# A change to a kernel

A Trainium2 kernel in Tile for eight cores. Each change is traced through the code before it is run; then its result is given, and at the end why.

## The inputs

From the reference program:

~~~python
kernel_name = 'mk_prb_d1_jaxref_r4_582514'
~~~

The reference program's inputs, by name, type and shape, before any split over the cores:

~~~text
L0_attn_x: bfloat16 [4, 1024, 256]
L0_attn_miu_x: bfloat16 [1, 1, 256]
L0_attn_lam: bfloat16 [5, 1, 1, 256]
L0_attn_A: bfloat16 [256, 160]
L0_attn_Bp: bfloat16 [5, 32, 256]
L0_attn_td_miu: bfloat16 [1, 1, 256]
L0_attn_tdA: bfloat16 [256, 64]
L0_attn_tdB: bfloat16 [64, 256]
L0_attn_u: bfloat16 [4, 64]
L0_attn_Wk: bfloat16 [256, 256]
L0_attn_Wv: bfloat16 [256, 256]
L0_attn_Wr: bfloat16 [256, 256]
L0_attn_Wo: bfloat16 [256, 256]
L0_attn_Wg1: bfloat16 [256, 160]
L0_attn_Wg2: bfloat16 [160, 256]
L0_attn_gamma: bfloat16 [256]
L0_attn_beta: bfloat16 [256]
L0_ffn_Wr: bfloat16 [256, 8]
L0_ffn_br: bfloat16 [8]
L0_ffn_W1: bfloat16 [8, 256, 512]
L0_ffn_b1: bfloat16 [8, 512]
L0_ffn_W2: bfloat16 [8, 512, 256]
L0_ffn_b2: bfloat16 [8, 256]
~~~

## The kernel

This version passes the check below. Parts that the changes do not touch are left out, as marked.

~~~python
import numpy as np
import ml_dtypes
from concourse import bass, mybir
from concourse.libnrt import (
    PhysicalAddress,
    get_dma_mask_from_physical,
    logical_to_physical_core_id,
)
BF = mybir.dt.bfloat16
F32 = mybir.dt.float32
U8 = mybir.dt.uint8
AF = mybir.ActivationFunctionType
OP = mybir.AluOpType
AX = mybir.AxisListType
C, H, E, NT = 256, 512, 8, 512
NTYPE = 8
# ... lines 17 to 49 left out
def kernel(tc, ins, outs):
# ... lines 51 to 80 left out
    pid = nc.tensor.partition_id()
    x2d = ins["L0_attn_x"][:].rearrange("b t c -> (b t) c")
# ... lines 83 to 86 left out
    with sb as P, pq as Q, po as PO, pf as PF:
        x_own = P.tile([128, 4, C], BF, name="x_own")
        x_l = P.tile([128, 5, C], BF, name="x_l")
        ca = P.tile([128, 168], BF, name="ca")
        cb = P.tile([128, 1760], BF, name="cb")
        idt = ca[:, 0:128]
# ... lines 93 to 96 left out
        iot = cb[:, 1152:1664].bitcast(mybir.dt.float16)
        msk = cb[:, 1664:1760].bitcast(U8).rearrange("p (a b) -> p a b", b=32)
        def lrows(first, p, s):
            return bass.AP(x2d.tensor, x2d.offset + first * C, [[C, p], [819 * C, s], [1, C]])
# ... lines 101 to 114 stand in the diff
            )
            nc.sync.dma_start(out=ca[:], in_=d_ca[r, :, :])
        prmA = P.tile([12, 128], BF, name="prmA")
        prmB = P.tile([6, 128], BF, name="prmB")
        a_w = P.tile([128, 2, 160], BF, name="a_w")
        bpz = P.tile([128, 4, C], BF, name="bpz")
        nc.vector.memset(bpz[:].rearrange("p a b -> p (a b)").bitcast(F32), 0.0)
        bp4 = P.tile([32, C], BF, name="bp4")
        def rowsp(ap):
            return ap.rearrange("(a p) -> a p", p=128)
        nc.gpsimd.dma_start(
            out=prmA[10:12, :], in_=ins["L0_attn_miu_x"][:].rearrange("a b (k p) -> (a b k) p", p=128)
        )
        nc.gpsimd.dma_start(
            out=prmA[0:10, :], in_=ins["L0_attn_lam"][:].rearrange("s a b (k p) -> (s a b k) p", p=128)
        )
        nc.gpsimd.dma_start(out=a_w[:], in_=ins["L0_attn_A"][:].rearrange("(k p) n -> p k n", p=128))
# ... lines 132 to 142 left out
        def wload(n):
            wraw[n] = P.tile([128, 2, C], BF, name="raw" + n)
            nc.sync.dma_start(
                out=wraw[n][:], in_=ins["L0_attn_" + n][:].rearrange("(k p) n -> p k n", p=128)
# ... lines 147 to 150 left out
        nc.sync.dma_start(out=tda[:], in_=ins["L0_attn_tdA"][:].rearrange("(k p) n -> p k n", p=128))
        brb = P.tile([128, E], BF, name="brb")
        nc.sync.dma_start(out=brb[:], in_=ins["L0_ffn_br"][:].unsqueeze(0).to_broadcast([128, E]))
        nc.sync.dma_start(out=cb[:], in_=d_cb[:])
        tdb = P.tile([65, C], BF, name="tdb")
        nc.sync.dma_start(out=tdb[0:64, :], in_=ins["L0_attn_tdB"][:])
        nc.sync.dma_start(
            out=tdb[64:65, :], in_=ins["L0_attn_td_miu"][:].rearrange("a b c -> (a b) c")
        )
# ... lines 160 to 168 stand in the diff
                in_=ins["L0_ffn_W1"][e : e + 2].rearrange("e (k p) h -> p e k h", p=128),
            )
        w1load(2)
        w1load(0)
        wg1 = P.tile([128, 2, 160], BF, name="wg1")
        nc.sync.dma_start(out=wg1[:], in_=ins["L0_attn_Wg1"][:].rearrange("(k p) n -> p k n", p=128))
        wg2a = P.tile([128, C], BF, name="wg2a")
# ... lines 176 to 184 stand in the diff
        nc.sync.dma_start(out=b2[:], in_=ins["L0_ffn_b2"][:])
        for e in (2, 0, 4, 6):
            nc.sync.dma_start(
                out=w2[:, e : e + 2],
                in_=ins["L0_ffn_W2"][e : e + 2].rearrange("e (k p) d -> p e k d", p=128),
            )
        epsr = P.tile([128, 2], F32, name="epsr")
        nc.vector.memset(epsr[:, 0:1], 1e-5)
# ... lines 193 to 200 stand in the diff
        nc.gpsimd.memset(a_full[:].rearrange("p a b c -> p (a b c)").bitcast(F32), 0.0)
        a32 = P.tile([128, 2, 8, 32], BF, name="a32")
        nc.gpsimd.memset(a32[:].rearrange("p a b c -> p (a b c)").bitcast(F32), 0.0)
        s0b = P.tile([128, 2, 64], BF, name="s0b")
        nc.vector.memset(s0b[:], 0.0)
        hw = P.tile([65, 512], BF, name="hw")
        nc.gpsimd.memset(hw[64:65, :], 1.0)
        def one():
            return Q.tile([128, 512], F32, name="one", tag="one")
        def fone():
            return PF.tile([128, 512], F32, name="fone", tag="f")
        st = P.tile([128, 9, 6], F32, name="st")
        mv = P.tile([128, 9, 2], F32, name="mv")
        nc.vector.memset(mv[:], 1.0)
        rs = P.tile([128, 9], F32, name="rs")
        rows = [106, 105, 105, 105, 105, 128, 128, 128, 128]
        xn_l = P.tile([128, 5, C], BF, name="xn_l")
        xn_o = P.tile([128, 4, C], BF, name="xn_o")
        def xin(i):
            return x_l[: rows[i], i, :] if i < 5 else x_own[:, i - 5, :]
        def stats(lo, hi):
            for i in range(lo, hi):
                nc.vector.bn_stats(st[: rows[i], i, :], xin(i))
                nc.vector.bn_aggr(mv[: rows[i], i, :], st[: rows[i], i, :])
            nc.scalar.activation(
                rs[:, lo:hi], mv[:, lo:hi, 1], AF.Abs_reciprocal_sqrt, bias=epsr[:, 0:1]
# ... lines 227 to 230 left out
        nc.scalar.activation(junk[:, 0:1], rs[0:1, 8:9], AF.Tanh)
        for i in range(5):
            nc.vector.tensor_scalar(
# ... lines 234 to 241 stand in the diff
        nc.tensor.transpose(pt[:, 0:12], prmA[:], idt[0:12, 0:12])
        nc.scalar.copy(pcA[:], pt[:, 0:12])
        om = P.tile([128, 2], F32, name="om")
        nc.scalar.activation(om[:], pcA[:, 10:12], AF.Copy, bias=1.0, scale=-1.0)
        a1 = P.tile([128, 2, 160], BF, name="a1")
        a2 = P.tile([128, 2, 160], BF, name="a2")
        for ct in range(2):
            nc.scalar.activation(a1[:, ct], a_w[:, ct], AF.Copy, scale=om[:, ct : ct + 1])
            nc.scalar.activation(a2[:, ct], a_w[:, ct], AF.Copy, scale=pcA[:, 10 + ct : 11 + ct])
        xrT = P.tile([128, 2, 512], BF, name="xrT")
        t = Q.tile([128, 2, 512], BF, name="tr", tag="one")
        for ct in range(2):
            for i in range(4):
                nc.tensor.transpose(
                    t[:, ct, i * 128 : i * 128 + 128], x_own[:, i, ct * 128 : ct * 128 + 128], idt
                )
        nc.scalar.copy(xrT[:], t[:])
        def wtrans(n, eng):
            t = PF.tile([128, 2, C], BF, name="wt", tag="f")
            for it in range(2):
                for ot in range(2):
                    nc.tensor.transpose(
                        t[:, it, ot * 128 : ot * 128 + 128],
                        wraw[n][:, ot, it * 128 : it * 128 + 128],
                        idt,
                    )
            o = P.tile([128, 2, C], BF, name="T" + n)
            eng(o[:], t[:])
            return o
        wkT = wtrans("Wk", nc.scalar.copy)
        wvT = wtrans("Wv", nc.scalar.copy)
        xlT = P.tile([128, 2, 5, 106], BF, name="xlT")
        for ct in range(2):
            t = Q.tile([128, 5, 106], BF, name="tl", tag="one")
            for s in range(5):
                r = rows[s]
# ... lines 278 to 289 stand in the diff
                dyn[:, 0:10].rearrange("p (s a) -> p s a", a=2),
# ... lines 291 to 298 stand in the diff
        for ct in range(2):
            for i in range(4):
                nc.tensor.transpose(
                    t[:, ct, i * 128 : i * 128 + 128], xn_o[:, i, ct * 128 : ct * 128 + 128], idt
                )
        nc.vector.tensor_copy(xnT[:, 0, 2:514], t[:, 0])
        nc.scalar.copy(xnT[:, 1, 2:514], t[:, 1])
        for ct in range(2):
            nc.vector.tensor_scalar(
                xnT[:, ct, 1:2], xlT[:, ct, 0, 105:106], dyn[:, 10:11], None, OP.mult
            )
        baT = P.tile([128, 2, 512], BF, name="baT")
        nc.vector.tensor_tensor(baT[:], xnT[:, :, 1:513], xnT[:, :, 2:514], OP.subtract)
# ... lines 312 to 319 stand in the diff
                dst,
                lhsT=(a2 if second else a1)[:, ct, 32 * j : 32 * j + 32],
                rhs=xlT[:, ct, s, 0:104] if second else xlT[:, ct, s, 1:105],
                start=(k == 0),
                stop=(k == 3),
            )
        for j in range(5):
# ... lines 327 to 340 stand in the diff
        cs = P.tile([128, 8], F32, name="cs")
        lg = P.tile(B48, F32, name="lgs")
        l2 = P.tile(B48, F32, name="l2")
        mx = P.tile([128, 4], F32, name="mx")
        oh = P.tile(B48, BF, name="oh")
        ol = P.tile(B48, BF, name="ol")
        ex = P.tile(B48, F32, name="ex")
        sm = P.tile([128, 4], F32, name="sm")
# ... lines 349 to 354 stand in the diff
        def route_a():
            t = PF.tile([128, 5, 8], F32, name="lg", tag="f")
            for i in range(4):
# ... lines 358 to 362 left out
            for ct in range(2):
                nc.tensor.matmul(t[:, 4], lhsT=ones[:], rhs=wr8[:, ct], start=(ct == 0), stop=(ct == 1))
            nc.vector.tensor_copy(cs[:], t[:, 4])
            nc.vector.tensor_tensor(
                l2[:], mv[:, 5:9, 0:1].to_broadcast(B48), cs[:].unsqueeze(1).to_broadcast(B48), OP.mult
            )
            nc.vector.tensor_tensor(lg[:], t[:, 0:4], l2[:], OP.subtract)
            nc.vector.tensor_tensor(lg[:], lg[:], rs[:, 5:9].unsqueeze(2).to_broadcast(B48), OP.mult)
            nc.vector.tensor_tensor(lg[:], lg[:], brb[:].unsqueeze(1).to_broadcast(B48), OP.add)
            nc.vector.tensor_reduce(mx[:], lg[:], AX.X, OP.max)
            nc.vector.tensor_tensor(lg[:], lg[:], mx[:].unsqueeze(2).to_broadcast(B48), OP.subtract)
            prib = pri.unsqueeze(1).to_broadcast(B48)
            nc.vector.scalar_tensor_tensor(l2[:], lg[:], 0.0, prib, OP.is_ge, OP.mult)
            nc.vector.tensor_reduce(mx[:], l2[:], AX.X, OP.max)
            mxb = mx[:].unsqueeze(2).to_broadcast(B48)
            nc.vector.tensor_tensor(oh[:], l2[:], mxb, OP.is_equal)
# ... lines 379 to 385 stand in the diff
                for n, (l, rr, q) in enumerate(mms):
                    nc.tensor.matmul(
                        tp[:, i], lhsT=l, rhs=rr[:, q], start=(n == 0), stop=(n == len(mms) - 1)
                    )
            for n, rr in enumerate((ol, oh)):
                for q in range(4):
# ... lines 392 to 397 stand in the diff
            t3 = P.tile([1, 2, 8], F32, name="t3")
            rn = P.tile([1, 10], F32, name="rn")
            nc.vector.tensor_copy(t2[:, 0:2], tp[0:1, 4:6])
            V = nc.gpsimd
            V.tensor_tensor(t2[:, 2], t2[:, 0], t2[:, 1], OP.add)
            V.tensor_scalar(rn[:, 0:4], t2[:, 2, 0:4], 1.0, None, OP.max)
            V.tensor_scalar(rn[:, 4:8], t2[:, 0, 4:8], -1.0, 512.0, OP.mult, OP.add)
            V.tensor_scalar(rn[:, 4:8], rn[:, 4:8], 1.0, None, OP.max)
            V.tensor_scalar(t3[:, 0], t2[:, 2], 0.5, None, OP.is_lt)
            V.tensor_scalar(t3[:, 1], t2[:, 0], 511.5, None, OP.is_lt)
            nc.vector.tensor_reduce(rn[:, 8:10], t3[:], AX.X, OP.add)
            V.tensor_scalar(rn[:, 9:10], rn[:, 9:10], -1.0, None, OP.add)
# ... lines 410 to 415 stand in the diff
        base = P.tile([128, 4, C], F32, name="base")
        def ffn():
            t = PF.tile([8, 512], BF, name="tg", tag="f")
            for i in range(4):
                nc.tensor.transpose(t[:, i * 128 : i * 128 + 128], oh[:, i], idt)
            nc.scalar.copy(o8[:], t[:])
            yield
            for ct in range(2):
                t = fone()
                for i in range(4):
                    nc.tensor.matmul(
                        t[:], lhsT=xn_o[:, i, ct * 128 : ct * 128 + 128], rhs=pm[:, i],
# ... lines 428 to 431 left out
                nc.scalar.copy(xs[:, ct], t[:])
                yield
            eng = [mybir.EngineType.PE]
# ... lines 435 to 438 left out
            ends = nc.values_load_multi_w_load_instructions(
                rni[0:1, 8:10], eng, min_val=0, max_val=7,
                skip_runtime_bounds_check_because="counts of eight flags of which at least one is 0",
            )[1]
            regs = [nc.tensor.shape_register(e) for e in range(E)]
# ... lines 444 to 446 left out
                )
            yield
            def cols(ap, e):
# ... lines 450 to 456 stand in the diff
                            cols(ps, e), lhsT=lhsT(e), rhs=cols(rhs, e),
                            start=(n == 0), stop=(n == len(terms) - 1), skip_group_check=True,
                        )
                    yield
                for col, e in ((0, ends[0]), (511, ends[1])):
                    for n, (lhsT, rhs) in enumerate(terms):
                        nc.tensor.matmul(
# ... lines 464 to 469 stand in the diff
            w2f = w2[:].rearrange("p e k d -> p (e k d)")
            hs = P.tile([128, 4, 512], BF, name="hs")
            for m in range(4):
                hp = fone()
# ... lines 474 to 481 stand in the diff
                t = PF.tile([128, 512], BF, name="tgm", tag="f")
                for i in range(4):
                    nc.tensor.transpose(
                        t[:, i * 128 : i * 128 + 128], pm[:, i, m * 128 : m * 128 + 128], idt
                    )
                nc.scalar.copy(pmT[:, m], t[:])
                yield
            ysb = P.tile([128, 2, 512], BF, name="ysb")
            for ct in range(2):
                yp = fone()
                yield from chain(
                    yp[:], [(lambda e, m=m: pick(w2f, e, m * 256 + ct * 128), hs[:, m]) for m in range(4)]
                )
                nc.scalar.copy(ysb[:, ct], yp[:])
                yield
            yss = P.tile([128, 4, C], BF, name="yss")
            t = PF.tile([128, 4, C], BF, name="tys", tag="f")
# ... lines 499 to 506 left out
            for g in range(2):
                t = fone()
                for i2 in range(2):
                    i = 2 * g + i2
                    dst = t[:, i2 * C : i2 * C + C]
                    nc.tensor.matmul(
                        dst, lhsT=o8[:, i * 128 : i * 128 + 128], rhs=b2[:], start=True, stop=False
                    )
                    for j in range(4):
                        nc.tensor.matmul(
                            dst, lhsT=pmT[:, j, i * 128 : i * 128 + 128], rhs=yss[:, j],
# ... lines 518 to 523 left out
        gen = ffn()
        def fill(n):
            for _ in range(n):
                next(gen, None)
        dx = {}
        def mix(s):
            rem = (pid * 2) % 5 + s
            d = P.tile([128, 2, 512], BF, name=f"dx{s}")
            for ct in range(2):
                m = one()
                if s < 4:
                    nc.tensor.matmul(
                        m[:],
                        lhsT=bpz[:, s, ct * 128 : ct * 128 + 128],
                        rhs=hT4f[:, bass.ds(rem, 512)],
                        start=True,
                        stop=True,
                    )
                else:
                    nc.tensor.matmul(
                        m[:],
                        lhsT=bp4[:, ct * 128 : ct * 128 + 128],
                        rhs=hTgf[:, bass.ds(rem, 512)],
                        start=True,
                        stop=True,
                    )
                nc.vector.scalar_tensor_tensor(
# ... lines 551 to 564 stand in the diff
        t = one()
# ... lines 566 to 571 stand in the diff
            t = one()
            tv = t[:].rearrange("p (a b) -> p a b", b=C)
            for i in range(2):
                o = (2 * g + i) * 128
                nc.tensor.matmul(tv[:, i], lhsT=hw[:, o : o + 128], rhs=tdb[:], start=True, stop=True)
            (nc.scalar.copy if g else nc.vector.tensor_copy)(w_tok[:, 2 * g : 2 * g + 2], tv)
        eg = P.tile([128, NTYPE, 2, 512], BF, name="eg")
        def decay(g, c):
            for ct in range(2):
                t = one()
                nc.tensor.matmul(
                    t[:],
                    lhsT=w_tok[:, c, ct * 128 : ct * 128 + 128],
                    rhs=tmx[:, g * 512 : g * 512 + 512],
                    start=True,
                    stop=True,
                )
                nc.scalar.activation(
                    eg[:, 4 * g : 4 * g + 4, ct, c * 128 : c * 128 + 128],
                    t[:].rearrange("p (a b) -> p a b", b=128),
                    AF.Exp,
                )
        ek = P.tile([128, 2, 512], F32, name="ek")
        for ct in range(2):
            t = one()
            nc.tensor.matmul(
# ... lines 598 to 612 stand in the diff
            for ct in range(2):
                nc.tensor.matmul(
                    t[:, 2 * c + ct : 2 * c + ct + 1],
                    lhsT=w_tok[:, c, ct * 128 : ct * 128 + 128],
                    rhs=ones[:, 0:1],
                    start=True,
# ... lines 619 to 625 stand in the diff
            t = one()
# ... lines 627 to 715 stand in the diff
            def half(ap, bit):
                return ap.rearrange("p a (m z b) -> p (a m) z b", z=2, b=b)[:, :, bit, :]
            nc.vector.tensor_tensor(half(ml[:, n], 1), half(rT[:], 1), half(eg[:, n], 1), OP.mult)
            nc.vector.tensor_tensor(half(ml[:, n], 0), half(kT[:], 0), half(eg[:, n], 0), OP.mult)
        def score_src(ty):
            if ty == 0:
                return ukT[:], rT[:]
            if ty == 1:
                return kT[:], rT[:]
            return ml[:, ty - 2], ml[:, ty - 2]
        def scores(rnd):
            sc = [one(), one()]
            for c in range(4):
                for ct in range(2):
                    for t2 in range(2):
                        ks, qs = score_src(2 * rnd + t2)
                        for b in range(4):
                            for hh in range(2):
# ... lines 734 to 767 left out
        def score5():
            s5 = [one(), one()]
            for c in range(4):
                for ct in range(2):
                    for b in range(2):
                        for hh in range(2):
                            mm = ml[64 * hh : 64 * hh + 64, 4, ct]
                            col = (2 * c + ct) * 32
                            o = c * 128 + 64 * b
                            nc.tensor.matmul(
                                s5[hh][64 * b : 64 * b + 32, col : col + 32],
                                lhsT=mm[:, o : o + 32],
                                rhs=mm[:, o + 32 : o + 64],
                                start=True,
                                stop=True,
                            )
            for hh in range(2):
                for b in range(2):
                    nc.scalar.copy(
# ... lines 787 to 816 stand in the diff
        t = one()
        proj(t[:], wg1, 0, 128, 4)
        nc.scalar.activation(hg0[:], t[:], AF.Tanh)
        t = one()
        proj(t[0:32, :], wg1, 128, 32, 4)
        nc.scalar.activation(hg1[:], t[0:32, :], AF.Tanh)
        fill(2)
        gT = P.tile([128, 2, 512], BF, name="gT")
        for ct in range(2):
            t = one()
# ... lines 827 to 832 left out
            nc.scalar.copy(gT[:, ct], t[:])
        nc.scalar.activation(junk[:, 1:2], epsr[0:1, 0:1], AF.Abs_reciprocal_sqrt)
        dp = P.tile([128, 4, 2], F32, name="dp")
        nc.gpsimd.tensor_copy(dp[:, 1], dtot[:, 0])
        nc.gpsimd.tensor_tensor(dp[:, 2], dp[:, 1], dtot[:, 1], OP.mult)
        nc.gpsimd.tensor_tensor(dp[:, 3], dp[:, 2], dtot[:, 2], OP.mult)
# ... lines 839 to 845 stand in the diff
        for hh in range(2):
            nc.tensor.matmul(
                yps[hh][:], lhsT=zed[:, 0:128], rhs=zed[:, 128:640], start=True, stop=False,
                skip_group_check=True,
            )
        for c in range(4):
            for ct in range(2):
                col = (2 * c + ct) * 64
                for hh in range(2):
                    ch = ct * 128 + hh * 64
                    nc.tensor.matmul(
                        yps[hh][:, col : col + 64],
                        lhsT=a_full[:, hh, 2 * c + ct, :],
                        rhs=v[:, c, ch : ch + 64],
                        start=False,
                        stop=False,
                        skip_group_check=True,
                    )
        for c in range(4):
            for ct in range(2):
                col = (2 * c + ct) * 64
                for hh in range(2):
                    p = slice(64 * hh, 64 * hh + 64)
                    nc.tensor.matmul(
                        yps[hh][:, col : col + 64],
                        lhsT=qt[p, ct, c * 128 : c * 128 + 128],
                        rhs=s_in[p, c, ct] if c else s0b[p, ct],
                        start=False,
# ... lines 874 to 884 stand in the diff
        o_sb = P.tile([128, 4, C], BF, name="o_sb")
        def hcol(c, hh, ct):
            return yps[hh][:, (2 * c + ct) * 64 : (2 * c + ct) * 64 + 64]
        for c in range(4):
            for ct in range(2):
                for hh in range(2):
                    nc.vector.bn_stats(ys[:, c, ct, hh], hcol(c, hh, ct))
                    nc.vector.bn_aggr(ym[:, c, ct, hh], ys[:, c, ct, hh])
# ... lines 893 to 905 stand in the diff
            for ct in range(2):
                nc.scalar.activation(
                    ynT[:, c, ct], t[:, ct], AF.Identity, bias=pcB[:, 4 + ct : 5 + ct],
# ... lines 909 to 914 stand in the diff
            nc.vector.tensor_tensor(o_sb[:, c], t[:], base[:, c], OP.add)
        outv = outs[0][:].rearrange("b t c -> (b t) c").rearrange("(r i p) c -> i p r c", p=128, i=4)
        for arm in tc.SwitchCoreId([mybir.EngineType.Pool, mybir.EngineType.SP], n=128):
            r = arm.logical % 8
            root_log = arm.logical - r
            root = logical_to_physical_core_id(root_log, arm.node_id_4, trn_type="TRN2")
            if r:
                pa = PhysicalAddress.from_phys(root, node_id=arm.node_id_4)
                for i in range(4):
                    cc.remote_dma(
                        land[:, i, r - 1],
                        o_sb[:, i],
                        remote_sem=recv2[i],
                        pid=pa.pnc,
                        routing_id=pa.rid,
                        dma_engine_mask=get_dma_mask_from_physical(arm.pa.phys, root),
                    )
            else:
                cc.wait_entry_barrier(synchronizes=[land[:]])
# ... lines 934 to 937 left out
                for i in range(4):
                    nc.sync.dma_start(out=outv[i][:, 0], in_=o_sb[:, i])
                    cc.wait_inc(recv2[i], n, acquire=[land[:, i]])
                    nc.sync.dma_start(out=outv[i][:, 1:8], in_=land[:, i])
        coll.__exit__(None, None, None)
~~~

## The check

Each version is built for the chip and then run in the instruction-level simulator with its race detector on. The run must end, and the outputs must be finite and agree with the reference within bounds. A version can fail by a data race, a semaphore race, a deadlock, NaN or inf, wrong values, a read of memory that it has not written, or a refusal by the build. The simulator fills memory that was never written with NaN and refuses most reads of bytes that still belong to an earlier tile. Tile gives a tile its slot at its first write; tiles of one tag take their slots in the order in which the code first writes them, while other ready work may be reordered; a deadlock over slots is found when the kernel is built. The race detector takes semaphore waits and drains, with what follows from them, as order. Queue order serves between TensorE's matmuls and transposes, except in the row-tile case below; on another engine it does not order a compute instruction's write after an earlier compute instruction's read, whatever the distance. It also counts as data races, when nothing orders them, two engines on one PSUM bank and 32-partition quadrant, reads included; two matmuls from different row tiles of one tiling mode into one bank and quadrant; and two Pool instructions in which different Q7 cores both read or both write the same 16 partitions, the cores being counted from each operand's start partition. A wait on an engine's compute instruction covers its earlier compute instructions. Most reads of SBUF or PSUM bytes last written under another tensor's name are refused, padding included.

## Change 1, to the kernel above

~~~diff
--- before.py
+++ after.py
@@ -101,14 +101,14 @@
         for arm in tc.SwitchCoreId([mybir.EngineType.SP], n=128):
             r = arm.logical % 8
             q0 = (512 * r) // 5
+            h0 = (512 * r + 4095) % 4096
+            nc.sync.dma_start(out=x_l[105:106, 0, :], in_=x2d[h0 : h0 + 1, :])
             if r:
                 nc.sync.dma_start(out=x_l[0:105], in_=lrows(q0 - 1, 105, 5))
             else:
                 nc.sync.dma_start(out=x_l[1:105], in_=lrows(0, 104, 5))
                 nc.sync.dma_start(out=x_l[0:1, 1:5], in_=lrows(818, 1, 4))
                 nc.sync.dma_start(out=x_l[0:1, 0, :], in_=x2d[0:1, :])
-            h0 = (512 * r + 4095) % 4096
-            nc.sync.dma_start(out=x_l[105:106, 0, :], in_=x2d[h0 : h0 + 1, :])
             nc.sync.dma_start(
                 out=x_own[:],
                 in_=x2d[512 * r : 512 * r + 512, :].rearrange("(i p) c -> p i c", p=128),
@@ -160,9 +160,8 @@
         wload("Wr")
         w1 = P.tile([128, E, 2, H], BF, name="w1")
         w2 = P.tile([128, E, 4, C], BF, name="w2")
-        b1f = P.tile([128, E * H], BF, name="b1f")
+        b1 = P.tile([8, H], BF, name="b1")
         b2 = P.tile([8, C], BF, name="b2")
-        nc.gpsimd.memset(b1f[:].bitcast(F32), 0.0)
         def w1load(e):
             nc.sync.dma_start(
                 out=w1[:, e : e + 2],
@@ -176,9 +175,7 @@
         nc.sync.dma_start(out=wg2a[:], in_=ins["L0_attn_Wg2"][0:128, :])
         wg2b = P.tile([32, C], BF, name="wg2b")
         nc.sync.dma_start(out=wg2b[:], in_=ins["L0_attn_Wg2"][128:160, :])
-        nc.sync.dma_start(
-            out=b1f[0:1, :], in_=ins["L0_ffn_b1"][:].rearrange("(o e) h -> o (e h)", o=1)
-        )
+        nc.sync.dma_start(out=b1[:], in_=ins["L0_ffn_b1"][:])
         w1load(4)
         w1load(6)
         wload("Wo")
@@ -193,8 +190,6 @@
         nc.vector.memset(epsr[:, 1:2], 4e-5)
         ones = P.tile([128, 128], BF, name="ones")
         nc.vector.memset(ones[:], 1.0)
-        onesr = P.tile([128, 512], BF, name="onesr")
-        nc.gpsimd.memset(onesr[:], 1.0)
         zed = P.tile([1, 640], BF, name="zed")
         nc.vector.memset(zed[:], 0.0)
         a_full = P.tile([128, 2, 8, 128], BF, name="a_full")
@@ -234,8 +229,6 @@
                 xn_l[: rows[i], i, :], xin(i), mv[: rows[i], i, 0:1], rs[: rows[i], i : i + 1],
                 OP.subtract, OP.mult,
             )
-        nmr = P.tile([128, 4], F32, name="nmr")
-        nc.vector.scalar_tensor_tensor(nmr[:], mv[:, 5:9, 0], -1.0, rs[:, 5:9], OP.mult, OP.mult)
         pcA = P.tile([128, 12], F32, name="pcA")
         pcB = P.tile([128, 6], F32, name="pcB")
         pt = PF.tile([128, 64], BF, name="pt", tag="f")
@@ -278,12 +271,8 @@
                 nc.tensor.transpose(
                     t[:, s, :r], xn_l[:r, s, ct * 128 : ct * 128 + 128], idt[:r, :r]
                 )
-            if ct == 0:
-                nc.scalar.copy(xlT[:, ct, 0, :], t[:, 0, :])
-                nc.scalar.copy(xlT[:, ct, 1:, :105], t[:, 1:, :105])
-            else:
-                nc.vector.tensor_copy(xlT[:, ct, 0, :], t[:, 0, :])
-                nc.vector.tensor_copy(xlT[:, ct, 1:, :105], t[:, 1:, :105])
+            nc.vector.tensor_copy(xlT[:, ct, 0, :], t[:, 0, :])
+            nc.vector.tensor_copy(xlT[:, ct, 1:, :105], t[:, 1:, :105])
             nc.vector.tensor_tensor(
                 xlT[:, ct, :, 0:2],
                 xlT[:, ct, :, 0:2],
@@ -291,8 +280,8 @@
                 OP.mult,
             )
         for i in range(4):
-            nc.scalar.activation(
-                xn_o[:, i, :], x_own[:, i, :], AF.Identity, bias=nmr[:, i : i + 1], scale=rs[:, 5 + i : 6 + i]
+            nc.vector.tensor_scalar(
+                xn_o[:, i, :], xin(5 + i), mv[:, 5 + i, 0:1], rs[:, 5 + i : 6 + i], OP.subtract, OP.mult
             )
         xnT = P.tile([128, 2, 514], BF, name="xnT")
         t = Q.tile([128, 2, 512], BF, name="to", tag="one")
@@ -312,8 +301,7 @@
         hT4 = P.tile([128, 104, 5], BF, name="hT4")
         hTg = P.tile([32, 104, 5], BF, name="hTg")
         za = Q.tile([128, 4, 104], F32, name="za", tag="one")
-        zb = Q.tile([128, 4, 104], F32, name="zb", tag="one")
-        zc = Q.tile([32, 2, 104], F32, name="zc", tag="one")
+        zb = Q.tile([128, 104], F32, name="zb", tag="one")
         def zmm(dst, s, j, k):
             ct, second = k // 2, k % 2
             nc.tensor.matmul(
@@ -327,14 +315,9 @@
             for k in range(4):
                 for s in range(4):
                     p = slice(32 * s, 32 * s + 32)
-                    zmm(za[p, j] if j < 4 else zb[p, 0], s, j, k)
-        for j in range(5):
-            for k in range(4):
-                zmm(zb[0:32, 1 + j] if j < 3 else zc[:, j - 3], 4, j, k)
+                    zmm(za[p, j] if j < 4 else zb[p], s, j, k)
         nc.scalar.activation(hT4[:, :, 0:4].rearrange("p q j -> p j q"), za[:], AF.Tanh)
-        nc.scalar.activation(hT4[:, :, 4], zb[:, 0], AF.Tanh)
-        nc.scalar.activation(hTg[:, :, 0:3].rearrange("p q j -> p j q"), zb[0:32, 1:4], AF.Tanh)
-        nc.scalar.activation(hTg[:, :, 3:5].rearrange("p q j -> p j q"), zc[:], AF.Tanh)
+        nc.scalar.activation(hT4[:, :, 4], zb[:], AF.Tanh)
         hT4f = hT4[:].rearrange("p q j -> p (q j)")
         hTgf = hTg[:].rearrange("p q j -> p (q j)")
         B48 = [128, 4, 8]
@@ -349,6 +332,7 @@
         pos = P.tile([128, 4], F32, name="pos")
         rni = P.tile([1, 12], mybir.dt.int32, name="rni")
         o8 = P.tile([8, 512], BF, name="o8")
+        own8 = P.tile([8, 512], BF, name="own8")
         pm = P.tile([128, 4, 512], BF, name="pm")
         pmT = P.tile([128, 4, 512], BF, name="pmT")
         xs = P.tile([128, 2, 512], BF, name="xs")
@@ -379,7 +363,7 @@
             nc.vector.tensor_tensor(ol[:], prib, mxb, OP.is_lt)
             nc.scalar.activation(ex[:], lg[:], AF.Exp)
         def route_b():
-            tp = PF.tile([128, 6, 8], F32, name="tp", tag="f")
+            tp = PF.tile([128, 7, 8], F32, name="tp", tag="f")
             for i in range(4):
                 mms = [(ones[:], ol, q) for q in range(4)] + [(ones[:], oh, q) for q in range(i)]
                 mms.append((tri, oh, i))
@@ -392,6 +376,15 @@
                     nc.tensor.matmul(
                         tp[:, 4 + n], lhsT=ones[:], rhs=rr[:, q], start=(q == 0), stop=(q == 3)
                     )
+            for n, rr in enumerate((ol, oh)):
+                for q in range(4):
+                    nc.tensor.matmul(
+                        tp[0:8, 6, n : n + 1], lhsT=rr[:, q], rhs=ones[:, 0:1],
+                        start=(q == 0), stop=(q == 3),
+                    )
+            run = P.tile([8, 2], F32, name="run")
+            nc.vector.tensor_copy(run[:], tp[0:8, 6, 0:2])
+            nc.vector.tensor_tensor(run[:, 1:2], run[:, 0:1], run[:, 1:2], OP.add)
             nc.vector.tensor_tensor(l2[:], tp[:, 0:4], oh[:], OP.mult)
             nc.vector.tensor_reduce(pos[:], l2[:], AX.X, OP.add)
             t2 = P.tile([1, 3, 8], F32, name="t2")
@@ -410,6 +403,9 @@
             V.tensor_copy(rni[:, 0:10], rn[:])
             for i in range(4):
                 nc.vector.tensor_scalar(pm[:, i], iot, pos[:, i : i + 1], None, OP.is_equal)
+            ge = P.tile([8, 512], BF, name="ge")
+            nc.vector.tensor_scalar(ge[:], iot[0:8], run[:, 0:1], None, OP.is_ge)
+            nc.vector.scalar_tensor_tensor(own8[:], iot[0:8], run[:, 1:2], ge[:], OP.is_lt, OP.mult)
             nc.vector.tensor_reduce(sm[:], ex[:], AX.X, OP.add)
             nc.vector.reciprocal(sm[:], sm[:])
         ORDER = (3, 2, 1, 0, 4, 5, 6, 7)
@@ -450,7 +446,7 @@
                 if e >= 4:
                     ap = bass.AP(ap.tensor, ap.offset + 511, [ap.ap[0], (-1, 512)])
                 return ap.shape_from_register(regs[e])
-            def chain(ps, terms):
+            def chain(ps, terms, last=None):
                 for e in ORDER:
                     for n, (lhsT, rhs) in enumerate(terms):
                         nc.tensor.matmul(
@@ -464,6 +460,10 @@
                             ps[:, col : col + 1], lhsT=lhsT(e), rhs=rhs[:, col : col + 1],
                             start=(n == 0), stop=(n == len(terms) - 1), skip_group_check=True,
                         )
+                if last:
+                    nc.tensor.matmul(
+                        ps, lhsT=last[0], rhs=last[1], start=False, stop=True, skip_group_check=True
+                    )
             def pick(w, e, lo):
                 return w[:, bass.ds(e * 1024 + lo, 128)]
             w1f = w1[:].rearrange("p e k h -> p (e k h)")
@@ -474,8 +474,8 @@
                 o = m * 128
                 yield from chain(
                     hp[:],
-                    [(lambda e, ct=ct: pick(w1f, e, ct * 512 + o), xs[:, ct]) for ct in range(2)]
-                    + [(lambda e: b1f[:, bass.ds(e * 512 + o, 128)], onesr[:])],
+                    [(lambda e, ct=ct: pick(w1f, e, ct * 512 + o), xs[:, ct]) for ct in range(2)],
+                    (b1[:, o : o + 128], own8[:]),
                 )
                 nc.scalar.activation(hs[:, m], hp[:], AF.Relu)
                 yield
@@ -551,14 +551,17 @@
                     d[:, ct], m[:], pcA[:, 2 * s + ct : 2 * s + ct + 1], baT[:, ct], OP.add, OP.mult
                 )
             dx[s] = d
+            if s >= 2:
+                x5 = P.tile([128, 2, 512], BF, name=f"x5{s}")
+                nc.gpsimd.tensor_tensor(x5[:], d[:], xnT[:, :, 2:514], OP.add)
+                dx[s] = x5
         def proj(dst, w, lo, n, s):
-            for ct in range(2):
+            mms = [(ct, dx[s][:, ct]) for ct in range(2)]
+            if s < 2:
+                mms = [(ct, xnT[:, ct, 2:514]) for ct in range(2)] + mms
+            for i, (ct, rhs) in enumerate(mms):
                 nc.tensor.matmul(
-                    dst, lhsT=w[:, ct, lo : lo + n], rhs=xnT[:, ct, 2:514], start=(ct == 0), stop=False
-                )
-            for ct in range(2):
-                nc.tensor.matmul(
-                    dst, lhsT=w[:, ct, lo : lo + n], rhs=dx[s][:, ct], start=False, stop=(ct == 1)
+                    dst, lhsT=w[:, ct, lo : lo + n], rhs=rhs, start=(i == 0), stop=(i == len(mms) - 1)
                 )
         route_a()
         mix(0)
@@ -566,6 +569,13 @@
         proj(t[0:64, :], tda, 0, 64, 0)
         nc.scalar.activation(hw[0:64, :], t[0:64, :], AF.Tanh)
         mix(1)
+        zd = PF.tile([32, 4, 104], F32, name="zd", tag="f")
+        zc = PF.tile([32, 104], F32, name="zc", tag="f")
+        for j in range(5):
+            for k in range(4):
+                zmm(zd[:, j] if j < 4 else zc[:], 4, j, k)
+        nc.scalar.activation(hTg[:, :, 0:4].rearrange("p q j -> p j q"), zd[:], AF.Tanh)
+        nc.scalar.activation(hTg[:, :, 4], zc[:], AF.Tanh)
         wrT = wtrans("Wr", nc.scalar.copy)
         w_tok = P.tile([128, 4, C], BF, name="w_tok")
         for g in range(2):
@@ -598,15 +608,21 @@
                 t[:], lhsT=tdb[:, ct * 128 : ct * 128 + 128], rhs=hw[:], start=True, stop=True
             )
             nc.scalar.activation(ek[:, ct], t[:], AF.Exp)
+        mix(2)
+        mix(3)
+        pt = PF.tile([128, 64], BF, name="pt2", tag="f")
+        nc.tensor.transpose(pt[:, 0:6], prmB[:], idt[0:6, 0:6])
+        nc.scalar.copy(pcB[:], pt[:, 0:6])
         kT = P.tile([128, 2, 512], BF, name="kT")
         for ot in range(2):
             t = one()
             proj(t[:], wkT, ot * 128, 128, 1)
             nc.vector.scalar_tensor_tensor(kT[:, ot], ek[:, ot], 1.0, t[:], OP.min, OP.mult)
-        decay(1, 0)
+            decay(1, ot)
+        ukT = P.tile([128, 2, 512], BF, name="ukT")
+        for ct in range(2):
+            nc.gpsimd.tensor_scalar(ukT[:, ct], kT[:, ct], pcB[:, ct : ct + 1], None, OP.mult)
         route_b()
-        mix(2)
-        decay(1, 1)
         dtot = P.tile([128, 4, 2], F32, name="dtot")
         t = Q.tile([128, 8], F32, name="tt", tag="one")
         for c in range(4):
@@ -619,7 +635,6 @@
                     stop=True,
                 )
         nc.scalar.activation(dtot[:].rearrange("p a b -> p (a b)"), t[:], AF.Exp)
-        fill(2)
         decay(1, 2)
         v = P.tile([128, 4, C], BF, name="v")
         for g in range(2):
@@ -627,89 +642,24 @@
             tv = t[:].rearrange("p (a b) -> p a b", b=C)
             for i in range(2):
                 o = (2 * g + i) * 128
-                for k in range(4):
-                    ct = k % 2
-                    lhsT = xnT[:, ct, 2 + o : 2 + o + 128] if k < 2 else dx[2][:, ct, o : o + 128]
-                    nc.tensor.matmul(tv[:, i], lhsT=lhsT, rhs=wvT[:, ct], start=(k == 0), stop=(k == 3))
+                for ct in range(2):
+                    nc.tensor.matmul(
+                        tv[:, i], lhsT=dx[2][:, ct, o : o + 128], rhs=wvT[:, ct],
+                        start=(ct == 0), stop=(ct == 1),
+                    )
             nc.vector.tensor_copy(v[:, 2 * g : 2 * g + 2], tv)
-        decay(1, 3)
-        mix(3)
-        fill(3)
-        kh = P.tile([128, 2, 512], BF, name="kh")
-        nc.vector.tensor_tensor(kh[:], kT[:], eg[:, 7], OP.mult)
-        khT = P.tile([128, 4, C], BF, name="khT")
+            if g == 0:
+                decay(1, 3)
+        decay(0, 0)
         rT = P.tile([128, 2, 512], BF, name="rT")
         for ot in range(2):
             t = one()
             proj(t[:], wrT, ot * 128, 128, 3)
             nc.scalar.copy(rT[:, ot], t[:])
-        decay(0, 0)
-        t = Q.tile([128, 4, C], BF, name="tk", tag="one")
-        for c in range(4):
-            for ct in range(2):
-                nc.tensor.transpose(
-                    t[:, c, ct * 128 : ct * 128 + 128], kh[:, ct, c * 128 : c * 128 + 128], idt[:]
-                )
-        nc.vector.tensor_copy(khT[:], t[:])
-        decay(0, 1)
-        fill(3)
-        ups = Q.tile([128, 4, 2, 64], F32, name="ups", tag="one")
-        for c in range(4):
-            for ct in range(2):
-                for hh in range(2):
-                    ch = ct * 128 + hh * 64
-                    nc.tensor.matmul(
-                        ups[64 * hh : 64 * hh + 64, c, ct, :],
-                        lhsT=khT[:, c, ch : ch + 64],
-                        rhs=v[:, c, ch : ch + 64],
-                        start=True,
-                        stop=True,
-                    )
-        sst = P.tile([128, 4, 2, 64], F32, name="sst")
-        s_end = P.tile([128, 2, 64], BF, name="s_end")
-        nc.vector.tensor_copy(sst[:, 0], ups[:, 0])
-        for c in range(1, 4):
-            for ct in range(2):
-                nc.vector.scalar_tensor_tensor(
-                    sst[:, c, ct],
-                    sst[:, c - 1, ct],
-                    dtot[:, c, ct : ct + 1],
-                    ups[:, c, ct],
-                    OP.mult,
-                    OP.add,
-                )
-        nc.vector.tensor_copy(s_end[:], sst[:, 3])
-        groups = [list(range(8))]
-        land = P.tile([128, 4, 7, C], BF, name="land")
-        coll = tc.collective(replica_groups=groups, shared_outs=[s0b[:], land[:]], sems=5)
-        cc = coll.__enter__()
-        recv, recv2 = cc.sems[0], cc.sems[1:]
-        if True:
-            for arm in tc.SwitchCoreId([mybir.EngineType.Pool], n=128):
-                r = arm.logical % 8
-                if r % 2 == 0:
-                    dst = logical_to_physical_core_id(arm.logical + 1, arm.node_id_4, trn_type="TRN2")
-                    pa = PhysicalAddress.from_phys(dst, node_id=arm.node_id_4)
-                    mask = get_dma_mask_from_physical(arm.pa.phys, dst)
-                    cc.remote_dma(
-                        s0b[:].rearrange("p a b -> p (a b)"),
-                        s_end[:].rearrange("p a b -> p (a b)"),
-                        remote_sem=recv,
-                        pid=pa.pnc,
-                        routing_id=pa.rid,
-                        dma_engine_mask=mask,
-                    )
-                else:
-                    src = logical_to_physical_core_id(arm.logical - 1, arm.node_id_4, trn_type="TRN2")
-                    mask = get_dma_mask_from_physical(src, arm.pa.phys)
-                    cc.wait_entry_barrier(synchronizes=[s0b[:]])
-                    cc.wait_inc(recv, bin(mask).count("1"), acquire=[s0b[:]])
-        ukT = P.tile([128, 2, 512], BF, name="ukT")
-        pt = PF.tile([128, 64], BF, name="pt2", tag="f")
-        nc.tensor.transpose(pt[:, 0:6], prmB[:], idt[0:6, 0:6])
-        nc.vector.tensor_copy(pcB[:], pt[:, 0:6])
-        for ct in range(2):
-            nc.vector.tensor_scalar(ukT[:, ct], kT[:, ct], pcB[:, ct : ct + 1], None, OP.mult)
+            decay(0, 1 + ot)
+        decay(0, 3)
+        qt = P.tile([128, 2, 512], BF, name="qt")
+        nc.gpsimd.tensor_tensor(qt[:], rT[:], eg[:, 6], OP.mult)
         ml = P.tile([128, 6, 2, 512], BF, name="ml")
         def mul(n):
             b = 2 << n
@@ -787,30 +737,90 @@
                         a_full[64 * b : 64 * b + 32, hh, :, 64 * b + 32 : 64 * b + 64],
                         s5[hh][64 * b : 64 * b + 32, 0:256].rearrange("p (a b) -> p a b", b=32),
                     )
-        qt = P.tile([128, 2, 512], BF, name="qt")
+        kh = P.tile([128, 2, 512], BF, name="kh")
+        nc.vector.tensor_tensor(kh[:], kT[:], eg[:, 7], OP.mult)
         scores(0)
         mul(5)
+        khT = P.tile([128, 4, C], BF, name="khT")
+        t = Q.tile([128, 4, C], BF, name="tk", tag="one")
+        for c in range(4):
+            for ct in range(2):
+                nc.tensor.transpose(
+                    t[:, c, ct * 128 : ct * 128 + 128], kh[:, ct, c * 128 : c * 128 + 128], idt[:]
+                )
+        nc.scalar.copy(khT[:], t[:])
+        fill(3)
+        ups = Q.tile([128, 4, 2, 64], F32, name="ups", tag="one")
+        for c in range(4):
+            for ct in range(2):
+                for hh in range(2):
+                    ch = ct * 128 + hh * 64
+                    nc.tensor.matmul(
+                        ups[64 * hh : 64 * hh + 64, c, ct, :],
+                        lhsT=khT[:, c, ch : ch + 64],
+                        rhs=v[:, c, ch : ch + 64],
+                        start=True,
+                        stop=True,
+                    )
+        sst = P.tile([128, 4, 2, 64], F32, name="sst")
+        s_end = P.tile([128, 2, 64], BF, name="s_end")
+        nc.vector.tensor_copy(sst[:, 0], ups[:, 0])
+        for c in range(1, 4):
+            for ct in range(2):
+                nc.vector.scalar_tensor_tensor(
+                    sst[:, c, ct],
+                    sst[:, c - 1, ct],
+                    dtot[:, c, ct : ct + 1],
+                    ups[:, c, ct],
+                    OP.mult,
+                    OP.add,
+                )
+        nc.vector.tensor_copy(s_end[:], sst[:, 3])
+        groups = [list(range(8))]
+        land = P.tile([128, 4, 7, C], BF, name="land")
+        coll = tc.collective(replica_groups=groups, shared_outs=[s0b[:], land[:]], sems=5)
+        cc = coll.__enter__()
+        recv, recv2 = cc.sems[0], cc.sems[1:]
+        if True:
+            for arm in tc.SwitchCoreId([mybir.EngineType.Pool], n=128):
+                r = arm.logical % 8
+                if r % 2 == 0:
+                    dst = logical_to_physical_core_id(arm.logical + 1, arm.node_id_4, trn_type="TRN2")
+                    pa = PhysicalAddress.from_phys(dst, node_id=arm.node_id_4)
+                    mask = get_dma_mask_from_physical(arm.pa.phys, dst)
+                    cc.remote_dma(
+                        s0b[:].rearrange("p a b -> p (a b)"),
+                        s_end[:].rearrange("p a b -> p (a b)"),
+                        remote_sem=recv,
+                        pid=pa.pnc,
+                        routing_id=pa.rid,
+                        dma_engine_mask=mask,
+                    )
+                else:
+                    src = logical_to_physical_core_id(arm.logical - 1, arm.node_id_4, trn_type="TRN2")
+                    mask = get_dma_mask_from_physical(src, arm.pa.phys)
+                    cc.wait_entry_barrier(synchronizes=[s0b[:]])
+                    cc.wait_inc(recv, bin(mask).count("1"), acquire=[s0b[:]])
+        fill(6)
         mul(4)
-        decay(0, 2)
-        decay(0, 3)
-        fill(2)
+        mix(4)
+        fill(4)
         score6()
-        mix(4)
-        fill(2)
-        score5()
-        fill(3)
+        fill(4)
         mul(0)
         mul(1)
+        score5()
+        fill(6)
         scores(1)
-        fill(4)
+        fill(6)
         mul(2)
         mul(3)
         scores(2)
+        fill(6)
         for b in range(4):
             (nc.vector.tensor_copy if b < 2 else nc.scalar.copy)(
                 a_full[32 * b : 32 * b + 32, :, :, 32 * b : 32 * b + 32], a32[32 * b : 32 * b + 32]
             )
-        nc.vector.tensor_tensor(qt[:], rT[:], eg[:, 6], OP.mult)
         woT = wtrans("Wo", nc.vector.tensor_copy)
         hg0 = P.tile([128, 512], BF, name="hg0")
         hg1 = P.tile([32, 512], BF, name="hg1")
@@ -839,7 +849,7 @@
         s_in = P.tile([128, 4, 2, 64], BF, name="s_in")
         for c in range(1, 4):
             for ct in range(2):
-                nc.vector.scalar_tensor_tensor(
+                nc.gpsimd.scalar_tensor_tensor(
                     s_in[:, c, ct], s0b[:, ct], dp[:, c, ct : ct + 1], sst[:, c - 1, ct], OP.mult, OP.add
                 )
         yps = [PO.tile([128, 512], F32, name="yps", tag="yps") for _ in range(2)]
@@ -874,11 +884,10 @@
                         stop=True,
                         skip_group_check=True,
                     )
-        while next(gen, 0) is None:
-            pass
         ys = P.tile([128, 4, 2, 2, 6], F32, name="ys")
         ym = P.tile([128, 4, 2, 2, 2], F32, name="ym")
         yr = P.tile([128, 4, 2, 2], F32, name="yr")
+        yb = P.tile([128, 4, 2], F32, name="yb")
         yn = P.tile([128, 4, 2, 2, 64], BF, name="yn")
         ynT = P.tile([128, 4, 2, 128], BF, name="ynT")
         yg = P.tile([128, 4, 2, 128], BF, name="yg")
@@ -893,13 +902,19 @@
             nc.scalar.activation(
                 yr[:, c], ym[:, c, :, :, 1], AF.Abs_reciprocal_sqrt, bias=epsr[:, 1:2]
             )
-        for c in range(4):
-            for ct in range(2):
-                for hh in range(2):
-                    nc.vector.tensor_scalar(
-                        yn[:, c, ct, hh], hcol(c, hh, ct), ym[:, c, ct, hh, 0:1], yr[:, c, ct, hh : hh + 1],
-                        OP.subtract, OP.mult,
-                    )
+            nc.vector.scalar_tensor_tensor(
+                yb[:, c], ym[:, c, :, 1, 0], -1.0, yr[:, c, :, 1], OP.mult, OP.mult
+            )
+            for ct in range(2):
+                nc.vector.tensor_scalar(
+                    yn[:, c, ct, 0], hcol(c, 0, ct), ym[:, c, ct, 0, 0:1], yr[:, c, ct, 0:1],
+                    OP.subtract, OP.mult,
+                )
+                nc.scalar.activation(
+                    yn[:, c, ct, 1], hcol(c, 1, ct), AF.Identity, bias=yb[:, c, ct : ct + 1],
+                    scale=yr[:, c, ct, 1:2],
+                )
+            fill(4)
             t = Q.tile([128, 2, 128], BF, name="ty", tag="one")
             for ct in range(2):
                 nc.tensor.transpose(t[:, ct], yn[:, c, ct].rearrange("p h i -> p (h i)"), idt)
@@ -909,6 +924,9 @@
                     scale=pcB[:, 2 + ct : 3 + ct],
                 )
             nc.vector.tensor_tensor(yg[:, c], ynT[:, c], gT[:, :, c * 128 : c * 128 + 128], OP.mult)
+        while next(gen, 0) is None:
+            pass
+        for c in range(4):
             t = Q.tile([128, C], F32, name="wo", tag="one")
             for ct in range(2):
                 nc.tensor.matmul(t[:], lhsT=yg[:, c, ct], rhs=woT[:, ct], start=(ct == 0), stop=(ct == 1))
~~~

### Trace

1. The hunks, in order.
- Halo load of `x_l[105:106, 0]` moves ahead of the main `x_l` loads.
- `b1f` [128,4096] and its memset become `b1` [8,512]; `onesr` and `nmr` go.
- `xlT` evacuation of both `ct` goes to VectorE; `xn_o` moves from ScalarE to VectorE `tensor_scalar`.
- `zb` shrinks to [128,104]; the `hTg` products move after `mix(1)` into `zd`, `zc` (pool PF, tag "f").
- `tp` grows to [128,7,8]; new `run`, `ge`, `own8`.
- `chain` gains `last`; the b1 term becomes one closing matmul.
- `mix(s>=2)` adds `x5` on GpSimd; `proj` and `v` use it.
- `mix(2)`, `mix(3)`, `pcB`, `ukT`, `decay` calls, `qt`, `kh`, and the collective block are reordered; fills are renumbered.
- `s_in` moves to GpSimd; the output loop splits, with `yb` and a ScalarE normalisation for `hh=1`.

2. Does the moved halo load collide with the others? It writes partition 105, slot 0. For r≠0 the main load writes partitions 0 to 104. For r=0 the loads write partitions 1:105 and row 0. All are disjoint, so the order among them is irrelevant.

3. `nmr` fed only `xn_o` as printed, and its replacement reads `xin(5+i)`, `mv`, `rs`. `xin(5)` is `x_own[:, 0, :]` with 128 partitions. This computes the same (x−mean)·rstd.

4. `hTg`: the trips are j=0..3 into `zd[:, j]` (4·104·4 = 1664 bytes, one bank) and j=4 into `zc` (416 bytes). Within each j, k runs 0..3 with `start=(k == 0)`. Each group finishes before the next start clears the bank's bits, and no later matmul accumulates into an earlier j. `hTg[:, :, 0:4]` and `[:, :, 4]` together write all five; the reader, `mix(4)`, comes later. Could the two "f" tiles block each other? `zd`'s reader needs only the j<4 products, so its release does not wait for `zc`. This closes.

5. `za`/`zb`: j outer, k middle, s inner. The four s go to different quadrants, so four open groups have separate bits. The Trainium skill's PSUM page says the bits are cleared per bank and quadrant. `zb[p]` for j=4 is a whole group per quadrant too.

6. Routing: `tp[0:8, 6, n : n + 1]` has lhsT [128,8], rhs [128,1], output [8,1]; the eight matmuls form two sequential groups. 7·8·4 = 224 bytes fit a bank. `run[:,0]` is the number of tokens of lower experts and `run[:,1]` becomes lower plus own. `ge` is iot≥run0; `own8` is (iot<run1)·ge. Each of the 512 sorted columns thus has one 1 among eight rows. As an idea `b1[:, o:o+128]ᵀ·own8` is the correct bias. Both operands are bf16 on 8 partitions starting at 0, written before the first `fill`.

7. Now the place where that product is added. In `chain`, the first trip is e=3: for n=0 `start=True`, n=1 `start=False`. Each later e (2,1,0,4,5,6,7) does the same on its own prefix or reversed prefix, overwriting columns that belong to it. Then the ends: col 0 with `ends[0]`, n=0 `start=True`; col 511 with `ends[1]`, n=0 `start=True`, n=1 adding. Last comes `ps, lhsT=last[0], rhs=last[1], start=False, stop=True` over all 512 columns.
Which bits are set when that last matmul runs? The PSUM page states that a `first_mm` matmul clears the bits, not the data, over the whole 2 KiB bank on the quadrants it writes. `hp` is a [128,512] F32 tile, exactly one bank, and every matmul here writes M=128, all four quadrants.

8. By hand: after e=3, its prefix columns have bits set. The start of e=2 clears all 512 and sets its own. After e=7 only e=7's columns are set. The start at col 0 leaves column 0 alone; the start at col 511 clears column 0 and leaves only column 511 set. The closing matmul, without `first_mm`, adds where set and overwrites where clear. Columns 0 to 510 become b1 alone; column 511 becomes W1ᵀx + b1.

9. Does anything restore the bits? `skip_group_check=True` is on every one of these matmuls, so no group check speaks up. No other matmul writes `hp` between. VectorE and ScalarE writes do not change bits, and none occurs. In the old form the bias was a term inside each e's group, after its own start and before the next, so no such dependence existed. By contrast `yps` opens with a single `zed` start over the bank and uses no further start. Consequence: `hs[:, m] = Relu(b1)` for 511 of 512 sorted tokens, for each m=0..3. The FFN loses its input. The values stay finite.

10. The W2 chain passes no `last`, so its groups behave as before. The final b2 product opens with its own start, as printed.

11. `proj`, s≥2: `x5 = dx + xnT` makes W·x + W·dx into W·(x+dx); two matmuls, start at i=0, stop at i=1. `v` likewise. The only difference is bf16 rounding. `x5` has SBUF operands, which GpSimd may take.

12. Decays: group 1 at c=0,1 inside the `kT` loop, c=2, then c=3 at g=0; group 0 at c=0, then 1 and 2 in the `rT` loop, then 3. All eight calls occur. `qt` (eg 6), `kh` (eg 7) and every `mul` follow. `ukT` reads `pcB`, written just before. `mul(4)` precedes `score5`, and `mul(0..3)` precede their `scores` rounds.

13. The collective block is whole: `s_end` is written, then sent; the odd arm keeps `wait_entry_barrier` and `wait_inc`. `s_in` on GpSimd reads `s0b`, `dp`, `sst`, all SBUF. The Trainium skill does not say that this opcode is refused there.

14. Tail: VectorE reads `yps[0]` while ScalarE reads `yps[1]`, which are two tiles and so two banks. `bn_stats` on both banks precedes; Tile serialises same-bank pairs of two engines within a tile. `base` is finished by the drain of `gen`, which now stands before the second loop that reads it. Slot counts of Q and PF are in omitted lines; no cycle follows from the printed ones.

15. Ranking: no race, unwritten read or refusal follows from the printed lines. The closing bias matmul in step 8 is certain on every schedule, because TensorE's matmuls into the one bank of `hp` keep their order. The expected failure is finite output with the FFN hidden layer replaced by relu(b1) in almost every column, which is far outside rounding.

Verdict before the run: it gives wrong values (chance of passing: 7 in 100).

### Result

The version was refused by the build.

~~~text
ValueError: I-2114: Engine Pool is invalid for TensorScalarPtr instruction. Must be DVE. A scalar_tensor_tensor runs only on the Vector engine (DVE), and the compiler refuses the program. Use nc.vector.scalar_tensor_tensor
~~~

## Trying a fix

The message refuses a `scalar_tensor_tensor` on Pool, which it calls TensorScalarPtr. The one printed is in the `s_in` loop, where change 1 replaced `nc.vector` by `nc.gpsimd`; step 13 let it pass. The Pool calls of `tensor_tensor` and `tensor_scalar` are other builders, so only this line returns to VectorE. The build stopped before any value was checked, so the fault of steps 7 to 9 is still present: each `start=True` clears the whole bank's bits, and the closing matmul of `chain` overwrites 511 columns. A repair can add the bias without relying on those bits. One product of `b1` and `own8` in its own PSUM tile, copied to SBUF and added by VectorE before the Relu, keeps the single bias matmul per `m`.

~~~diff
--- before.py
+++ after.py
@@ -447,5 +447,5 @@
                     ap = bass.AP(ap.tensor, ap.offset + 511, [ap.ap[0], (-1, 512)])
                 return ap.shape_from_register(regs[e])
-            def chain(ps, terms, last=None):
+            def chain(ps, terms):
                 for e in ORDER:
                     for n, (lhsT, rhs) in enumerate(terms):
@@ -461,8 +461,4 @@
                             start=(n == 0), stop=(n == len(terms) - 1), skip_group_check=True,
                         )
-                if last:
-                    nc.tensor.matmul(
-                        ps, lhsT=last[0], rhs=last[1], start=False, stop=True, skip_group_check=True
-                    )
             def pick(w, e, lo):
                 return w[:, bass.ds(e * 1024 + lo, 128)]
@@ -471,11 +467,15 @@
             hs = P.tile([128, 4, 512], BF, name="hs")
             for m in range(4):
+                o = m * 128
+                t = fone()
+                nc.tensor.matmul(t[:], lhsT=b1[:, o : o + 128], rhs=own8[:], start=True, stop=True)
+                hb = P.tile([128, 512], F32, name="hb")
+                nc.scalar.copy(hb[:], t[:])
                 hp = fone()
-                o = m * 128
                 yield from chain(
                     hp[:],
                     [(lambda e, ct=ct: pick(w1f, e, ct * 512 + o), xs[:, ct]) for ct in range(2)],
-                    (b1[:, o : o + 128], own8[:]),
-                )
+                )
+                nc.vector.tensor_tensor(hp[:], hp[:], hb[:], OP.add)
                 nc.scalar.activation(hs[:, m], hp[:], AF.Relu)
                 yield
@@ -850,5 +850,5 @@
         for c in range(1, 4):
             for ct in range(2):
-                nc.gpsimd.scalar_tensor_tensor(
+                nc.vector.scalar_tensor_tensor(
                     s_in[:, c, ct], s0b[:, ct], dp[:, c, ct : ct + 1], sst[:, c - 1, ct], OP.mult, OP.add
                 )
~~~

The refused opcode is back on VectorE. The bias no longer depends on bits that later starts clear: `hp` holds the W1 products, and `hb` adds one expert's bias per column. The bias tile is copied out before `hp` is first written, so no additional "f" tile must stay open. `hb` takes 2 KiB per partition, against 9 KiB freed with `b1f` and `onesr`. The reordered Pool work and the unseen pool sizes could still hide another fault. Chance of passing: 74 in 100.

The patched version passed the check.

The run confirms that the two edits together pass; it was a check, not a run on a chip. The edit to `s_in` cures the refusal. The bias edit was never tested alone, so the need for it rests on steps 7 to 9. Given up are `s_in` on Pool and the closing matmul inside `chain`; each `m` gains a ScalarE copy and a VectorE add. The copy of the bias tile stands before the first write of `hp` only in the code: with more than one "f" slot nothing makes that write wait for it, and the slot count is in lines left out.

## Why change 1 failed

A `scalar_tensor_tensor` runs only on the Vector engine. The rule comes from the build's message. Operands, shapes and order play no part in it; the original kernel held the same six instructions, and `nc.vector` protected them there.

The second fault has its own rule, which the Trainium skill's PSUM page gives. A matmul with `start=True` clears the written-bits over the whole bank on the quadrants it writes, and a later one without it adds only where the bit is set. The bias term inside each expert's group protected the original. No run showed this fault by itself: the refusal came first, and the passing run carried both edits.

On a chip. The build refuses this version, so no program exists and nothing reaches a chip.

The trace in hindsight. Step 13 went wrong. It checked that the operands were in SBUF, but not that Pool accepts the operation, and took a rule it had not found as permission. The printed code gave a warning: every other printed `scalar_tensor_tensor` is on `nc.vector`, while the neighbouring Pool lines for `dp` use `tensor_copy` and `tensor_tensor`. Step 15's "no race, unwritten read or refusal follows" rested on that step.

Steps 7 to 9 reasoned soundly about the closing `b1` matmul. The patched version removes the construction and its outputs agree with the reference, which fits the reasoning without proving it. The verdict of wrong values fell with step 13, because a refusal precedes any computed value.

To carry over. When a change moves an instruction from `nc.vector` to `nc.gpsimd`, check that this exact operation is legal on Pool, apart from where its operands lie: `scalar_tensor_tensor` is refused there, while this kernel's `tensor_tensor` calls with `OP.add` and `OP.mult` are accepted.
